# A change to a kernel

A Trainium2 kernel in raw Bass. Each change is traced through the code before it is run; then its result is given, and at the end why.

## The inputs

From the reference program:

~~~python
kernel_name = 'mk_prb_d2_jaxref_r8_e3fe69'
~~~

The reference program's inputs, by name, type and shape:

~~~text
L0_attn_x: float32 [8, 512, 128]
L0_attn_Wqkv: float32 [384, 128]
L0_attn_bqkv: float32 [384]
L0_attn_gq: float32 [128]
L0_attn_gk: float32 [128]
L0_attn_Wout: float32 [128, 128]
L0_attn_bout: float32 [128]
L0_attn_gout: float32 [128]
L0_ffn_weight: float32 [128, 128]
L0_ffn_bias: float32 [128]
L1_attn_key: float32 [256, 2, 128]
L1_attn_value: float32 [256, 2, 128]
L1_attn_mag_q: float32 []
L1_attn_dir_q: float32 [128, 128]
L1_attn_A_q: float32 [8, 128]
L1_attn_B_q: float32 [128, 8]
L1_attn_bias_q: float32 [128]
L1_attn_mag_v: float32 []
L1_attn_dir_v: float32 [128, 128]
L1_attn_A_v: float32 [8, 128]
L1_attn_B_v: float32 [128, 8]
L1_attn_bias_v: float32 [128]
L1_attn_k_w: float32 [128, 128]
L1_attn_k_b: float32 [128]
L1_attn_out_w: float32 [128, 128]
L1_attn_out_b: float32 [128]
L1_ffn_w_gate: float32 [16, 128]
L1_ffn_w1_e: float32 [16, 64, 128]
L1_ffn_w3_e: float32 [16, 64, 128]
L1_ffn_w2_e: float32 [16, 128, 64]
L1_ffn_w1_s: float32 [128, 128]
L1_ffn_w3_s: float32 [128, 128]
L1_ffn_w2_s: float32 [128, 128]
~~~

## The kernel

This version passes the check below. Parts that the changes do not touch are left out, as marked.

~~~python
from contextlib import ExitStack
import numpy as np
import concourse.bass as bass
from concourse import mybir
ALU = mybir.AluOpType
ACT = mybir.ActivationFunctionType
AX_X = mybir.AxisListType.X
F32 = mybir.dt.float32
F32R = mybir.dt.float32r
I32 = mybir.dt.int32
P = 128
NB, L, D = 8, 512, 128
NJ = L // P
NT = NB * NJ
H, HD = 16, 8
MXB = 32
NBLK = D // MXB
# ... lines 18 to 37 left out
NROOT = 5 * NJ
EXP_BITS = 0x7F800000
MARK = -2.0
def build(nc, d, out):
    with ExitStack() as ctx:
# ... lines 43 to 45 left out
        def sba(name, shape, dt=F32):
            return early.enter_context(nc.sbuf_tensor(name, shape, dt))
# ... lines 48 to 51 left out
        def bc(ap, axis, n):
            ap = ap.unsqueeze(axis)
            shape = list(ap.shape)
            shape[axis] = n
            return ap.to_broadcast(shape)
        def f32(ap):
            return ap.bitcast(F32)
        def after(eng, s, n):
            if isinstance(n, int) and n <= 0:
                return
            eng.wait_ge(s, n)
        x = sb("x", [P, NB, NJ, D])
        ident = sb("ident", [P, P])
        qkv2 = sb("qkv2", [P, NB, NJ, QKVG])
        xT_hi = sb("xT_hi", [P, NB, NJ, P], F32R)
        xT_lo = sb("xT_lo", [P, NB, NJ, P], F32R)
        w1_hi = sb("w1_hi", [P, FW], F32R)
        w1_lo = sb("w1_lo", [P, FW], F32R)
        w3_hi = sb("w3_hi", [P, FW], F32R)
        w3_lo = sb("w3_lo", [P, FW], F32R)
        w2 = sb("w2", [P, NS, D])
        wout2 = sb("wout2", [P, D])
        bout2 = sb("bout2", [P, 1])
        tri = sb("tri", [P, NG, NG])
        wraw = sb("wraw", [P, FW])
        rope_c = sba("rope_c", [P, NJ, 2, D])
        rope_s = sba("rope_s", [P, NJ, 2, D])
# ... lines 79 to 85 stand in the diff
        g_qk = sba("g_qk", [P, 2, D])
        g_out = sba("g_out", [P, D])
        headmask = sba("headmask", [P, D + H])
        wout = sba("wout", [P, D])
        wd = sba("wd", [P, D])
        wdT = sba("wdT", [P, D])
        wmx_s = sba("wmx_s", [P, 2, NBLK])
        ones_raw = sba("ones_raw", [P, P])
        ones2 = sba("ones2", [P, P], F32R)
        wmx, b_raw, b_hi = (qkv2[:, b].rearrange("p j f -> p (j f)") for b in range(NB - 3, NB))
        b_raw, b_hi = (t[0:2, 0:NBIAS] for t in (b_raw, b_hi))
        b_sel = sba("b_sel", [2, 2])
        bias2 = sba("bias2", [P, NBIAS], F32R)
        bias_qkv = bias2[:, 0:QKV]
        bias_out = bias2[:, QKV:QKV + D]
        bias_ffn = bias2[:, QKV + D:QKV + 2 * D]
# ... lines 102 to 114 left out
        root = sba("root", [P, 5, NROOT])
# ... lines 116 to 119 left out
        amax = sba("amax", [P, 3, NJ * NBLK])
        xd = sba("xd", [P, NJ, D])
        xdT = sba("xdT", [P, NJ, P])
        v_ext = sba("v_ext", [P, NJ, D + H])
        rope_ab = sba("rope_ab", [P, NJ, 2, D])
# ... lines 125 to 133 left out
        T0, T1, Q0, Q1, VK, ND0, ND1, Q2 = (
            bank(n) for n in ("T0", "T1", "Q0", "Q1", "VK", "ND0", "ND1", "Q2"))
        QB = (Q0, Q1)
        def tiles(b):
            return b[:, :].rearrange("p (j f) -> p j f", j=NJ)
# ... lines 139 to 172 left out
        stats1_ready, stats2_ready = sem("stats1_ready"), sem("stats2_ready")
        ln_value = sem("ln_value")
        rms_value = sem("rms_value")
        rooted = sem("rooted")
        rsqrt_step = sem("rsqrt_step")
        LNV, RSQ = 2, 5
        xn_ready = sem("xn_ready")
        xnT_ps = sem("xnT_ps")
        xnT_ready = sem("xnT_ready")
        mx_scale = sem("mx_scale")
        mx_y = sem("mx_y")
# ... lines 184 to 186 left out
        xdT_ps = sem("xdT_ps")
        xdT_ready = sem("xdT_ready")
        qkv_ps = sem("qkv_ps")
        qkv_act = sem("qkv_act")
        qkv_rope = sem("qkv_rope")
        rope_sum = sem("rope_sum")
# ... lines 193 to 204 left out
        ffn_ps = sem("ffn_ps")
# ... lines 206 to 280 left out
        STEPS = NB + 4
        DEPTH = 5
        def chunk(i, k):
            c = i - k
            return c if not isinstance(i, int) or 0 <= c < NB else None
        def run(i, k, part):
            c = chunk(i, k)
            if c is not None:
                part(c)
        LAST_L1 = NB - 3
        def run_next(i, k, part):
            c = chunk(i, k)
            if c is not None and not (isinstance(c, int) and c >= LAST_L1):
                part(c)
        def run_end(i, k, part):
            c = chunk(i, k)
            if isinstance(c, int) and c >= LAST_L1:
                part(c)
        def l1_bank(c, j):
            if isinstance(c, int) and c >= LAST_L1:
                return (Q2, Q0, Q1)[(NJ * (c - LAST_L1) + j) % 3]
            return Q2
        def pipeline(eng, step, last_step=None):
            for i in range(STEPS - 1):
                step(i)
            (last_step or step)(STEPS - 1)
        def at(i, n):
            return isinstance(i, int) and i == n
        def after_first(i):
            return not isinstance(i, int) or i > 0
        def before_last(i):
            return not isinstance(i, int) or i < STEPS - 1
        def upto(c):
            return min(c, NB) if isinstance(c, int) else c
# ... lines 315 to 318 left out
        def comb_bank(h):
            return (T0, Q2)[h]
        def side(half, s):
            return (half + s) % 2
        def follow(n, j, half):
            if isinstance(n, int) and n == NSLOT - 1:
                return None
            return (j, 1) if half == 0 else (j + 1, 0)
        def blocks(t):
            return t[:, :, :].rearrange("p j (g f) -> p (j g) f", f=MXB)
# ... lines 329 to 366 left out
        def exp_of(act):
            def run(n, half):
                act.wait_ge(s_sub, n + 1)
                after(act, pv_prod, TH * n)
                after(act, p_sum, 2 * n)
                act.activation(prob[:, :, :, :], scr[:, half], ACT.Exp, scale=SCALE).then_inc(p_ready, 1)
            return run
        @block.scalar
        def _(act):
# ... lines 376 to 382 left out
            def evac(dst, src, wait, free, signal, count=1):
                act.wait_ge(*wait)
                for f in free:
                    after(act, *f)
                act.activation(dst, src, ACT.Copy).then_inc(signal, count)
# ... lines 388 to 397 left out
            def vu_norm():
                act.wait_ge(vu_norm_ps, 1)
                act.activation(vu_n[:, 0, :], T1[:, 0:2], ACT.Sqrt).then_inc(vu_root, 1)
# ... lines 401 to 403 left out
            def weights_of_step(i):
                if at(i, 2):
                    vu_squares()
                if at(i, 3):
                    vu_norm()
                if at(i, 4):
                    high_part(wl1_hi[:, :], w_l1[:, :], wl1_scaled, 1, wl1_hi_ready)
                if at(i, STEPS - 3):
                    high_part(w1_hi[:, :], wraw[:, :], ld_w1, 32, w1_hi_ready)
            def load_w3():
                act.wait_ge(w1_ready, 1)
                act.dma_start(wraw[:, 0:FW - P], d["w3T"]).then_inc(ld_w3, 16)
                act.dma_start(wraw[:, FW - P:FW], d["w3sT"]).then_inc(ld_w3, 16)
            def normalise_tiles(dst, src, k, which):
                for j in which:
                    a = act.activation(dst[:, j, :], src[:, j, :], ACT.Identity, bias=shift[:, k, j:j + 1],
# ... lines 420 to 433 stand in the diff
            def attnT_evac(c):
                evac(attnT[:, :, :], tiles(T0), (attnT_ps, c + 1), [], attnT_ready)
            def xn2T_hi_evac(c):
                evac(xTs_hi[:, :, :], tiles(T1), (xn2T_ps, c + 1), [(xTs_free, c + 1)], xn2T_hi)
            def qkv_tile(j):
                def part(c):
                    q = QB[j % 2]
                    act.wait_ge(qkv_rope, NJ * c + j + 1)
                    if j == 0:
                        after(act, vk_ps, c)
                    for n in range(2):
                        act.activation(q[:, n * D:(n + 1) * D], q[:, n * D:(n + 1) * D], ACT.Square,
                                       accum_out=ss[:, 2 * j + n:2 * j + n + 1])
                    act.activation(v_ext[:, j, 0:D], q[:, 2 * D:QKV], ACT.Copy).then_inc(qkv_act, 1)
                return part
            def out_squares(c):
                act.wait_ge(out_ps, c + 1)
                for j in range(NJ):
                    a = act.activation(sq_dump[:, j, :], ND0[:, j * D:(j + 1) * D], ACT.Square,
                                       accum_out=ss[:, 2 * NJ + j:2 * NJ + j + 1])
                a.then_inc(out_sq, 1)
            def l1_tile(j):
# ... lines 456 to 487 stand in the diff
                run_end(i, 4, l1_tile(3))
                if at(i, 1):
                    evac(wdT[:, :], ND1[:, 0:P], (wdT_ps, 1), [], wdT_ready)
                if at(i, STEPS - 3):
                    load_w3()
            def sigmoid(h):
                act.wait_ge(l1_kept, NH * (h + 1))
                b = slice(TH * h, TH * h + TH)
                act.activation(sc[:, NH * h:NH * h + NH, :],
# ... lines 497 to 508 stand in the diff
                l1_tile(3)(NB - 2)
                xn2T_hi_evac(NB - 1)
                sigmoid(0)
                for j in range(NJ):
                    l1_tile(j)(NB - 1)
            weights_l0()
            pipeline(act, step, last_step)
            sigmoid(1)
            exp_done = exp_of(act)
            def combT_evac(h):
                act.wait_ge(combT_ps, h + 1)
                act.activation(combT[:, TH * h:TH * h + TH, :], tiles(comb_bank(h)), ACT.Copy)\
                    .then_inc(combT_ready, 1)
            combT_evac(0)
            def slot(n, j, half):
                for s in range(NS):
# ... lines 525 to 527 left out
                    else:
                        after(act, hid_ready, NS * n + s - 1)
# ... lines 530 to 533 left out
                    if at(n, 0) and s == COMB_SLICE:
                        combT_evac(1)
                    if s == 8:
                        evac(attT[:, :, :], tiles(Q2), (attT_ps, n + 1), [], attT_ready)
            def yT_evac(n):
                if isinstance(n, int) and n == 0:
                    return
                act.wait_ge(y_ps, NS * n)
                act.activation(yT[:, :, :], tiles(VK), ACT.Identity, bias=bout2[:, 0:1]).then_inc(yT_ready, 1)
# ... lines 543 to 546 left out
        def _(pool):
# ... lines 548 to 550 left out
            at = 0
            for name, w in (("bqkv", QKV), ("bout", D), ("bffn", D)):
                pool.dma_start(b_raw[:, at:at + w], d[name].partition_broadcast(2)).then_inc(ld_bias, 16)
                at += w
            pool.dma_start(b_raw[:, at:at + QKVG], d["bl1"].partition_broadcast(2)).then_inc(ld_bias, 16)
            for n, g in enumerate(("gq", "gk")):
                pool.dma_start(g_qk[:, n, :], d[g].partition_broadcast(P)).then_inc(ld_gain, 16)
            pool.dma_start(g_out[:, :], d["gout"].partition_broadcast(P)).then_inc(ld_gain, 16)
            pool.dma_start(A2[:, 0, :], d["A_q"]).then_inc(ld_dora, 16)
            pool.dma_start(A2[:, 1, :], d["A_v"]).then_inc(ld_dora, 16)
            pool.dma_start(B2[:, 0, :], d["B_qT"]).then_inc(ld_dora, 16)
            pool.dma_start(B2[:, 1, :], d["B_vT"]).then_inc(ld_dora, 16)
            pool.dma_start(dir2[:, 0, :], d["dir_qT"]).then_inc(ld_dora, 16)
            pool.dma_start(dir2[:, 1, :], d["dir_vT"]).then_inc(ld_dora, 16)
            pool.dma_start(mag2[:, 0:1], d["mag_q"].partition_broadcast(P)).then_inc(ld_dora, 16)
            pool.dma_start(mag2[:, 1:2], d["mag_v"].partition_broadcast(P)).then_inc(ld_dora, 16)
            pool.dma_start(w_l1[:, D:2 * D], d["k_wT"]).then_inc(ld_dora, 16)
            pool.dma_start(w_l1[:, QKV:QKVG], d["w_gateT"]).then_inc(ld_dora, 16)
# ... lines 569 to 575 stand in the diff
                pool.tensor_tensor(mxy[:, :, :], mxy[:, :, :], mxm[:, :, :], ALU.add).then_inc(mx_q, 1)
                pool.wait_ge(mx_q, 2 * c + 1)
                pool.tensor_tensor(mxy[:, :, :], mxy[:, :, :], mxm[:, :, :], ALU.subtract).then_inc(mx_q, 1)
                pool.wait_ge(mx_q, 2 * c + 2)
                after(pool, xdT_ps, c)
# ... lines 581 to 591 stand in the diff
                pool.tensor_tensor(x[:, c], x[:, c], l0_sum[:, :, :], ALU.add).then_inc(x1_ready, 1)
            def step(i):
                run(i, 1, mx_over_scale)
                run(i, 3, residual)
                run(i, 1, mx_round)
                run(i, 1, rope_add)
            pipeline(pool, step)
            def product_qk(n, t, j, half):
                after(pool, qk_red, TH * n + t - 1)
                settle(pool)
                pool.tensor_tensor(prod_qk[:, t % 2], bc(qkv2[:, TH * half + t, j, 0:D], 1, NB),
                                   qkv2[:, :, j, D:2 * D], ALU.mult).then_inc(qk_prod, 1)
            def products_pv(n, j):
                pool.wait_ge(p_ready, n + 1)
                for t in range(TH):
                    u = TH * n + t
                    after(pool, pv_red, u - 1)
                    settle(pool)
                    pool.tensor_tensor(
                        prod_pv[:, t % 2].rearrange("p (h e) b -> p b h e", e=HD),
                        bc(prob[:, t], 3, HD),
                        qkv2[:, :, j, 2 * D:QKV].rearrange("p b (h e) -> p b h e", e=HD),
                        ALU.mult).then_inc(pv_prod, 1)
# ... lines 615 to 622 left out
            def normalise(n):
# ... lines 624 to 626 left out
                pool.tensor_tensor(heads(att), heads(att), bc(psum_p[:, 1], 3, HD), ALU.mult)\
# ... lines 628 to 641 left out
        def _(pe):
            def transposes(bank_, src, n=NJ, rows=P, signal=None):
                for j in range(n):
                    t = pe.transpose(bank_[0:rows, j * P:(j + 1) * P], src(j), ident[:, :])
                t.then_inc(signal, 1)
# ... lines 647 to 652 left out
                pe.wait_ge(ld_w0, 48)
            def weights_l1():
                pe.wait_ge(wd_ready, 1)
                pe.transpose(ND1[:, 0:P], wd[:, :], ident[:, :]).then_inc(wdT_ps, 1)
                pe.wait_ge(ld_dora, 160)
                for n in range(2):
                    t = mm(ND0[:, n * D:(n + 1) * D], A2[:, n, :], B2[:, n, :], True, True)
                t.then_inc(vu_ps, 1)
            def vu_norm():
                pe.wait_ge(vu_sq_ready, 1)
                mm(T1[:, 0:2], ones_raw[:, :], vu_ss[:, :], True, True).then_inc(vu_norm_ps, 1)
            def xd_transposes(c):
                pe.wait_ge(xd_ready, c + 1)
                if at(c, 1):
                    pe.wait_ge(vu_root, 1)
                transposes(T1, lambda j: xd[:, j, :], signal=xdT_ps)
# ... lines 669 to 677 stand in the diff
                pe.wait_ge(qkv_act, NJ * c + NJ)
                pe.wait_ge(feat_ready, c + 1)
                for j in range(NJ):
                    t = mm(VK[:, 0:D + H], kf[:, j, :], v_ext[:, j, :], j == 0, j == NJ - 1)
                t.then_inc(vk_ps, 1)
            def xn2_transposes(i):
                def part(c):
                    pe.wait_ge(xn2_ready, 2 * c + 2)
                    pe.wait_ge(qfT_ready, upto(i - 1))
                    transposes(T1, lambda j: xn2[:, j, :], signal=xn2T_ps)
                return part
            def qkv_tile(j):
                def part(c):
                    q = QB[j % 2]
                    if j == 0:
                        pe.wait_ge(xnT_ready, c + 1)
                    after(pe, qkv_act, NJ * c + j - 1)
                    mm(q[:, 0:QKV], ones2[:, :], bias_qkv, True, False)
                    mm(q[:, 0:QKV], xnT[:, j, :], wqkv[:, :], False, True).then_inc(qkv_ps, 1)
                return part
            def numerators(c):
                pe.wait_ge(vk_ready, c + 1)
                pe.wait_ge(qfT_ready, c + 1)
                after(pe, proj_scaled, c)
# ... lines 702 to 705 left out
            def attn_transposes(i):
                def part(c):
                    pe.wait_ge(attn_ready, c + 1)
                    pe.wait_ge(xnT_ready, upto(i))
                    transposes(T0, lambda j: attn[:, j, :], signal=attnT_ps)
                return part
            def output_product(c):
                pe.wait_ge(attnT_ready, c + 1)
                mm(ND0[:, :], ones2[:, :], bc(bias_out, 1, NJ), True, False)
# ... lines 715 to 717 left out
            def ffn_product(c):
                pe.wait_ge(xdT_ready, c + 1)
                after(pe, l0_ready, c)
                if isinstance(c, int) and c == 0:
                    pe.wait_ge(wdT_ready, 1)
                mm(ND1[:, :], ones2[:, :], bc(bias_ffn, 1, NJ), True, False)
                for j in range(NJ):
                    t = mm(ND1[:, j * D:(j + 1) * D], xdT[:, j, :], wdT[:, :], False, j == NJ - 1)
                t.then_inc(ffn_ps, 1)
            def l1_tile(j):
                def part(c):
                    q = l1_bank(c, j)
                    if j == 0:
                        pe.wait_ge(xn2T_lo, c + 1)
                    if at(c, 0) and j == 0:
                        pe.wait_ge(wl1_ready, 1)
                    if isinstance(c, int) and c >= LAST_L1:
                        pe.wait_ge(l1_kept, max(NJ * c + j - 2, NJ * LAST_L1))
                        pe.wait_ge(qkv_act, NT)
                    elif j > 0:
                        pe.wait_ge(l1_kept, NJ * c + j)
                    mm(q[:, 0:QKVG], ones2[:, :], bias_l1, True, False)
                    mm(q[:, 0:QKVG], xTs_hi[:, j, :], wl1_hi[:, :], False, False)
                    mm(q[:, 0:QKVG], xTs_hi[:, j, :], wl1_lo[:, :], False, False)
# ... lines 742 to 758 stand in the diff
                run(i, 4, l1_tile(0))
                run(i, 2, output_product)
                run(i, 4, l1_tile(1))
                run_end(i, 4, l1_tile(2))
                run_end(i, 4, l1_tile(3))
                if at(i, 1):
                    weights_l1()
                if at(i, 2):
                    vu_norm()
            weights_l0()
            pipeline(pe, step)
            pe.wait_ge(xn2T_lo, NB)
            def comb_transposes(h):
                pe.wait_ge(comb2_ready, h + 1)
                transposes(comb_bank(h), lambda t: comb2[:, NJ * (TH * h + t):NJ * (TH * h + t + 1), :]
                           .rearrange("p j e -> p (j e)"), signal=combT_ps)
# ... lines 775 to 781 left out
            UB = (T0, T1)
            CB = (ND0, ND1)
            def down(n, s):
                pe.wait_ge(hid_ready, NS * n + s + 1)
                if s == 0:
                    after(pe, yT_ready, n)
                mm(VK[:, :], w2[:, s, :], hid[:, s % 3, :], s == 0, s == NS - 1).then_inc(y_ps, 1)
            def down_two_before(n, s):
                if s >= 2:
                    down(n, s - 2)
                elif not (isinstance(n, int) and n == 0):
# ... lines 793 to 795 left out
            def attention_transposes(n):
                pe.wait_ge(att_ready, n + 1)
                after(pe, fin_ready, n)
                transposes(Q2, lambda t: att[:, t, :], signal=attT_ps)
# ... lines 800 to 802 left out
            def output_transposes(n):
                if isinstance(n, int) and n == 0:
# ... lines 805 to 807 left out
                transposes(Q2, lambda t: yT[:, t, :], signal=yback_ps)
            def slot(n, j, half):
# ... lines 810 to 812 left out
                for s in range(NS):
                    w = slice(s * P, (s + 1) * P)
                    after(pe, sg_ready, NS * n + s - 1)
# ... lines 816 to 819 left out
                    after(pe, hid_ready, NS * n + s - 1)
# ... lines 821 to 827 left out
                    if at(n, 0) and s == COMB_SLICE:
# ... lines 829 to 831 left out
                    if s == NS - 1:
                        if at(n, 0):
                            pe.wait_ge(combT_ready, 2)
                        attention_transposes(n)
            slots(pe, slot)
            for s in range(2):
                down_two_before(NSLOT, s)
            output_transposes(NSLOT)
        @block.vector
        def _(dve):
            V = nc.vector
            def stats(k, signal):
                def part(c):
                    if k == 0 and isinstance(c, int):
                        dve.wait_ge(ld_x[min(c, 2)], 16)
                    if k == 1:
                        dve.wait_ge(x1_ready, c + 1)
                    for j in range(NJ):
                        t = V.bn_stats(bst[:, k, j, :], x[:, c, j, :])
# ... lines 851 to 863 stand in the diff
                run(i, 1, lambda c: dve.wait_ge(qkv_act, NJ * c + NJ))
                run(i, 2, lambda c: dve.wait_ge(out_sq, c + 1))
# ... lines 866 to 873 stand in the diff
                dve.wait_ge(rsqrt_step, at + 2)
                V.scalar_tensor_tensor(root[:, 3, :], root[:, 3, :], -0.5, root[:, 0, :], ALU.mult, ALU.mult)\
                    .then_inc(rsqrt_step, 1)
                dve.wait_ge(rsqrt_step, at + 3)
                V.scalar_tensor_tensor(root[:, 4, :], root[:, 3, :], 1.5, root[:, 2, :], ALU.add, ALU.mult)\
                    .then_inc(rsqrt_step, 1)
                dve.wait_ge(rsqrt_step, at + 4)
                V.scalar_tensor_tensor(shift[:, :, :], mv[:, :, :, 0], -1.0,
                                       root[:, 4, 0:2 * NJ].rearrange("p (n j) -> p n j", j=NJ),
                                       ALU.mult, ALU.mult).then_inc(rsqrt_step, 1)
            def weights_l0():
                k = [1]
                def done(ins):
                    ins.then_inc(w_step, 1)
                    k[0] += 1
                    dve.wait_ge(w_step, k[0])
                dve.wait_ge(ld_w0, 48)
                wb = wd[:, :].rearrange("p (g f) -> p g f", f=MXB)
                done(V.tensor_reduce(wmx_s[:, 0, :], wb, AX_X, ALU.max, apply_absolute_value=True))
                done(V.tensor_scalar(wmx_s[:, 0, :], wmx_s[:, 0, :], 1.0 / FP6_MAX, 1e-30, ALU.mult, ALU.max))
                done(V.reciprocal(wmx_s[:, 1, :], wmx_s[:, 0, :]))
                m0, m1, m2 = (wmx[:, n * D:(n + 1) * D] for n in range(3))
                grp = lambda a: a.rearrange("p (g f) -> p g f", f=MXB)
                done(V.tensor_tensor(grp(m0), wb, bc(wmx_s[:, 1, :], 2, MXB), ALU.mult))
                done(V.tensor_scalar(m1.bitcast(I32), m0.bitcast(I32), EXP_BITS, None, ALU.bitwise_and))
                done(V.tensor_scalar(m1, m1, 1.0, FP6_MAGIC, ALU.max, ALU.mult))
                done(V.tensor_tensor(m2, m0, m1, ALU.add))
                done(V.tensor_tensor(m2, m2, m1, ALU.subtract))
                V.tensor_tensor(wb, grp(m2), bc(wmx_s[:, 0, :], 2, MXB), ALU.mult).then_inc(wd_ready, 1)
# ... lines 903 to 905 left out
                V.scalar_tensor_tensor(bias2[0:2, :], b_raw, b_sel[:, 1:2], b_hi, ALU.mult, ALU.add)\
                    .then_inc(bias_ready, 1)
                return k[0]
            def rope_table(n):
# ... lines 910 to 914 left out
                gain = bc(g_qk[:, n, :], 1, NJ)
                V.tensor_tensor(rope_c[:, :, n, :], rope_c[:, :, 0, :], gain, ALU.mult)
                for r in range(2):
                    t = V.tensor_tensor(pr(rope_s[:, :, n, :])[:, :, :, r], pr(rope_s[:, :, 0, :])[:, :, :, r],
                                        pr(gain)[:, :, :, 1 - r], ALU.mult)
# ... lines 920 to 922 left out
            def vu_sum():
                dve.wait_ge(vu_ps, 1)
                dve.wait_ge(ld_dora, 160)
                for n in range(2):
                    V.tensor_tensor(w_l1[:, 2 * n * D:(2 * n + 1) * D], dir2[:, n, :], ND0[:, n * D:(n + 1) * D],
                                    ALU.add).then_inc(vu_ready, 1)
            def vu_scaled(k):
                dve.wait_ge(vu_root, 1)
                V.tensor_scalar(vu_n[:, 1, :], vu_n[:, 0, :], 1e-8, None, ALU.add).then_inc(w_step, 1)
                dve.wait_ge(w_step, k + 1)
                V.reciprocal(vu_n[:, 2, :], vu_n[:, 1, :]).then_inc(w_step, 1)
                dve.wait_ge(w_step, k + 2)
                V.tensor_tensor(vu_n[:, 3, :], vu_n[:, 2, :], mag2[:, :], ALU.mult).then_inc(w_step, 1)
                dve.wait_ge(w_step, k + 3)
                for n in range(2):
                    w = w_l1[:, 2 * n * D:(2 * n + 1) * D]
                    t = V.tensor_scalar(w, w, vu_n[:, 3, n:n + 1], None, ALU.mult)
                t.then_inc(wl1_scaled, 1)
            def low_part(dst, src, hi, hi_ready, ready):
                dve.wait_ge(hi_ready, 1)
                V.tensor_tensor(dst, src, f32(hi), ALU.subtract).then_inc(ready, 1)
            dve.wait_ge(ones_set, 2)
            V.tensor_copy(ones2[:, :], ones_raw[:, :]).then_inc(bias_ready, 1)
            V.memset(bst[:, :, :, :], 1.0)
            V.memset(root[:, :, :], 1.0)
# ... lines 948 to 961 stand in the diff
                V.tensor_scalar(amax[:, 1, :], amax[:, 0, :], 1.0 / FP6_MAX, 1e-30, ALU.mult, ALU.max)\
                    .then_inc(mx_scale, 1)
                dve.wait_ge(mx_scale, 3 * c + 2)
                V.reciprocal(amax[:, 2, :], amax[:, 1, :]).then_inc(mx_scale, 1)
            def mx_magic(c):
                dve.wait_ge(mx_y, c + 1)
                V.tensor_scalar(mxm[:, :, :].bitcast(I32), mxy[:, :, :].bitcast(I32), EXP_BITS, None,
                                ALU.bitwise_and).then_inc(mx_m, 1)
                dve.wait_ge(mx_m, 2 * c + 1)
                V.tensor_scalar(mxm[:, :, :], mxm[:, :, :], 1.0, FP6_MAGIC, ALU.max, ALU.mult)\
                    .then_inc(mx_m, 1)
            def rope_tile(j):
                def part(c):
                    q = QB[j % 2]
                    dve.wait_ge(qkv_ps, NJ * c + j + 1)
                    V.tensor_tensor(rope_a[:, j, :], q[:, 0:2 * D],
                                    rope_c[:, j].rearrange("p n f -> p (n f)"), ALU.mult)
                    V.tensor_tensor(pairs_of(rope_b[:, j, :]), pairs_of(q[:, 0:2 * D])[:, :, ::-1],
                                    pairs_of(rope_s[:, j].rearrange("p n f -> p (n f)")), ALU.mult)\
                        .then_inc(qkv_rope, 1)
                return part
# ... lines 983 to 989 stand in the diff
            def head_blocks(c):
                dve.wait_ge(vk_ps, c + 1)
                V.tensor_tensor(vk_bd[:, :], VK[:, 0:D + H], headmask[:, :], ALU.mult).then_inc(vk_ready, 1)
            def attention(c):
                dve.wait_ge(num_ps, c + 1)
                V.scalar_tensor_tensor(den[:, 0], bc(qk_norms(1)[:, :, 0], 2, H), DEN_EPS,
                                       VK[:, 256:256 + NJ * H].rearrange("p (j h) -> p j h", h=H),
                                       ALU.mult, ALU.add).then_inc(den_step, 1)
                dve.wait_ge(den_step, 2 * c + 1)
                V.reciprocal(den[:, 1], den[:, 0]).then_inc(den_step, 1)
                dve.wait_ge(den_step, 2 * c + 2)
                heads = lambda a: a.rearrange("p (t e) -> p t e", e=HD)
                V.tensor_tensor(heads(attn[:, :, :].rearrange("p j f -> p (j f)")), heads(ND0[:, :]),
                                bc(den[:, 1].rearrange("p j h -> p (j h)"), 2, HD), ALU.mult)\
                    .then_inc(attn_ready, 1)
            def projection_scaled(c):
                for j in range(NJ):
                    t = V.scalar_tensor_tensor(l0_sum[:, j, :], ND0[:, j * D:(j + 1) * D],
                                               root[:, 4, 4 * NJ + j:4 * NJ + j + 1], g_out[:, :],
                                               ALU.mult, ALU.mult)
                t.then_inc(proj_scaled, 1)
            def plus_ffn(c):
                dve.wait_ge(proj_scaled, c + 1)
                dve.wait_ge(ffn_ps, c + 1)
                V.tensor_tensor(l0_sum[:, :, :], l0_sum[:, :, :], tiles(ND1), ALU.add).then_inc(l0_ready, 1)
            def xn2T_lo_part(c):
                dve.wait_ge(xn2T_hi, c + 1)
# ... lines 1017 to 1035 stand in the diff
                    low_part(wl1_lo[:, :], w_l1[:, :], wl1_hi[:, :], wl1_hi_ready, wl1_ready)
                run(i, 2, head_blocks)
                run(i, 3, plus_ffn)
                if at(i, STEPS - 3):
                    low_part(w1_lo[:, :], wraw[:, :], w1_hi[:, :], w1_hi_ready, w1_ready)
                run(i, 1, rope_tile(0))
# ... lines 1042 to 1051 stand in the diff
                    rms_values(i)
                if at(i, 1):
                    vu_sum()
            def scores(n, t, half):
                u = TH * n + t
                dve.wait_ge(qk_prod, u + 1)
                if t == 0:
                    after(dve, p_ready, n - 1)
                V.tensor_reduce(scr[:, half, t], prod_qk[:, t % 2].rearrange("p b (h e) -> p b h e", e=HD), AX_X,
                                ALU.add).then_inc(qk_red, 1)
            def less_max(n, half):
                dve.wait_ge(qk_red, TH * n + TH)
                V.tensor_reduce(smax[:, :, :], scr[:, half].rearrange("p t b h -> p t h b"), AX_X, ALU.max)\
                    .then_inc(s_max, 1)
                dve.wait_ge(s_max, n + 1)
                V.tensor_tensor(scr[:, half], scr[:, half], bc(smax[:, :, :], 2, NB), ALU.subtract)\
                    .then_inc(s_sub, 1)
            def values(n, t):
                u = TH * n + t
                dve.wait_ge(pv_prod, u + 1)
                if t == 0:
                    after(dve, attT_ps, n)
                V.tensor_reduce(att[:, t], prod_pv[:, t % 2], AX_X, ALU.add)\
                    .then_inc(pv_red, 1)
            def sum_of_p(n):
                dve.wait_ge(p_ready, n + 1)
                after(dve, att_ready, n)
                V.tensor_reduce(psum_p[:, 0], prob[:, :, :, :].rearrange("p t b h -> p t h b"), AX_X, ALU.add)\
# ... lines 1080 to 1088 left out
            def route(h):
                tiles_of = slice(NH * h, NH * h + NH)
# ... lines 1091 to 1093 left out
                V.tensor_tensor(pairs[:, :, 0:3], s4[:, :, 0:3], s4[:, :, 1:4], ALU.add)
                V.tensor_tensor(pairs[:, :, 3:5], s4[:, :, 0:2], s4[:, :, 2:4], ALU.add)
                done(V.tensor_tensor(pairs[:, :, 5:6], s4[:, :, 0:1], s4[:, :, 3:4], ALU.add))
                done(V.tensor_reduce(gs[:, :], pairs[:, :, :], AX_X, ALU.max))
                gv = gs[:, :].rearrange("p (t g) -> p t g", g=NG)
                V.tensor_tensor(cmp_gt[:, :, :, :], bc(gv, 2, NG), bc(gv, 3, NG), ALU.is_gt)
                done(V.tensor_tensor(cmp_eq[:, :, :, :], bc(gv, 2, NG), bc(gv, 3, NG), ALU.is_equal))
                flat = lambda a: a[:, :, :, :].rearrange("p t g f -> p t (g f)")
                done(V.tensor_tensor(flat(cmp_eq), flat(cmp_eq),
                                     bc(tri[:, :, :].rearrange("p g f -> p (g f)"), 1, NH), ALU.mult))
                done(V.tensor_tensor(flat(cmp_gt), flat(cmp_gt), flat(cmp_eq), ALU.add))
                done(V.tensor_reduce(rank[:, :], cmp_gt[:, :, :, :].rearrange("p t g f -> p (t g) f"), AX_X, ALU.add))
                done(V.tensor_scalar(allowed[:, :], rank[:, :], float(TOPG), None, ALU.is_lt))
                V.tensor_scalar(minus1[:, :], allowed[:, :], -1.0, None, ALU.add)
                by_group = lambda a: a[:, :, :].rearrange("p t (g e) -> p (t g) e", e=EG)
                done(V.tensor_tensor(by_group(sa), s4, bc(allowed[:, :], 2, EG), ALU.mult))
                done(V.tensor_tensor(by_group(masked), by_group(sa), bc(minus1[:, :], 2, EG), ALU.add))
# ... lines 1111 to 1118 left out
                done(V.tensor_tensor(wsel[:, :, :], chosen[:, :, :], sa[:, :, :], ALU.mult))
                done(V.tensor_reduce(wsum[:, 0, :], wsel[:, :, :], AX_X, ALU.add))
                done(V.tensor_scalar(wsum[:, 1, :], wsum[:, 0, :], ROUTE_EPS, None, ALU.add))
                done(V.reciprocal(wsum[:, 2, :], wsum[:, 1, :]))
                done(V.tensor_tensor(wsel[:, :, :], wsel[:, :, :], bc(wsum[:, 2, :], 2, NE), ALU.mult))
# ... lines 1124 to 1133 left out
            UB = (T0, T1)
            CB = (ND0, ND1)
            def weighted(n, s, k):
                if s < NS - 1:
                    dve.wait_ge(sg_ready, NS * n + s + 1)
                    dve.wait_ge(c_ps, (NS - 1) * n + s + 1)
                    V.tensor_tensor(sgc[:, k, :], CB[k][:, :], sg[:, k, :], ALU.mult)\
                        .then_inc(sgc_ready, 1)
            def hidden(n, s, k):
# ... lines 1143 to 1147 left out
                after(dve, y_ps, NS * n + s - 2)
                src = sgc if s < NS - 1 else sg
                V.tensor_tensor(hid[:, s % 3, :], UB[k][:, :], src[:, k, :], ALU.mult)\
                    .then_inc(hid_ready, 1)
            def residual(n, j, half):
                dve.wait_ge(yback_ps, n + 1)
                dve.wait_ge(fin_free, n + 1)
                V.tensor_tensor(fin[:, half], x[:, TH * half:TH * half + TH, j, :], tiles(Q2), ALU.add)\
                    .then_inc(fin_ready, 1)
            def slot(n, j, half):
                first = isinstance(n, int) and n == 0
# ... lines 1159 to 1226 left out
~~~

## The check

Each version is built for the chip and then run in the instruction-level simulator with its race detector on. The run must end, and the outputs must be finite and agree with the reference within bounds. A version can fail by a data race, a semaphore race, a deadlock, NaN or inf, wrong values, a read of memory that it has not written, or a refusal by the build. The simulator fills memory that was never written with NaN and refuses most reads of bytes that still belong to an earlier tile. The race detector takes semaphore waits and drains, with what follows from them, as order. Queue order serves between TensorE's matmuls and transposes, except in the row-tile case below; on another engine it does not order a compute instruction's write after an earlier compute instruction's read, whatever the distance. It also counts as data races, when nothing orders them, two engines on one PSUM bank and 32-partition quadrant, reads included; two matmuls from different row tiles of one tiling mode into one bank and quadrant; and two Pool instructions in which different Q7 cores both read or both write the same 16 partitions, the cores being counted from each operand's start partition. A wait on an engine's compute instruction covers its earlier compute instructions. Most reads of SBUF or PSUM bytes last written under another tensor's name are refused, padding included.

## Change 1, to the kernel above

~~~diff
--- before.py
+++ after.py
@@ -79,7 +79,7 @@
         wqkv = sba("wqkv", [P, QKV])
         rope_a = sba("rope_a", [P, NJ, 2 * D])
         rope_b = sba("rope_b", [P, NJ, 2 * D])
-        xn = sba("xn", [P, NJ, D])
+        xn = sba("xn", [P, 2, NJ, D])
         xnT = sba("xnT", [P, NJ, P])
         mxy = sba("mxy", [P, NJ, D])
         mxm = sba("mxm", [P, NJ, D])
@@ -420,14 +420,14 @@
                                        scale=root[:, 4, k * NJ + j:k * NJ + j + 1])
                 return a
             def xn_tiles(c):
-                after(act, mx_y, c)
-                normalise_tiles(xn, x[:, c], 0, range(NJ)).then_inc(xn_ready, 1)
+                after(act, mx_y, c - 1)
+                normalise_tiles(xn[:, c % 2], x[:, c], 0, range(NJ)).then_inc(xn_ready, 1)
             def xn2_tiles(half):
                 return lambda c: normalise_tiles(xn2, x[:, c], 1, (2 * half, 2 * half + 1)).then_inc(xn2_ready, 1)
             def xnT_evac(c):
                 evac(xnT[:, :, :], tiles(T0), (xnT_ps, c + 1), [], xnT_ready)
             def xdT_evac(c):
-                evac(xdT[:, :, :], tiles(T1), (xdT_ps, c + 1), [], xdT_ready)
+                evac(xdT[:, :, :], tiles(T1), (xdT_ps, c + 1), [(ffn_ps, c)], xdT_ready)
             def qfT_evac(c):
                 act.wait_ge(qfT_ps, c + 1)
                 act.activation(qfT[:, :, :], tiles(T1), ACT.Relu).then_inc(qfT_ready, 1)
@@ -456,32 +456,35 @@
                 def part(c):
                     evac(qkv2[:, c, j, :], l1_bank(c, j)[:, 0:QKVG], (l1_ps, NJ * c + j + 1), [], l1_kept)
                 return part
+            def norms_rooted(i):
+                act.wait_ge(ln_value, LNV * (i + 1))
+                act.wait_ge(rms_value, i + 1)
+                act.activation(root[:, 1, :], root[:, 0, :], ACT.Sqrt).then_inc(rooted, 1)
             def step(i):
-                if after_first(i):
-                    act.wait_ge(ln_value, LNV * i)
-                    act.wait_ge(rms_value, i)
-                    act.activation(root[:, 1, :], root[:, 0, :], ACT.Sqrt).then_inc(rooted, 1)
+                norms_rooted(i)
+                weights_of_step(i)
+                run(i, 1, xnT_evac)
+                run(i, 2, xdT_evac)
                 run_next(i, 5, l1_tile(2))
-                weights_of_step(i)
-                if after_first(i):
-                    act.wait_ge(rsqrt_step, RSQ * i)
-                run(i, 1, xn_tiles)
-                run_next(i, 5, l1_tile(3))
-                run(i, 2, xdT_evac)
-                run(i, 1, xnT_evac)
-                run(i, 2, qfT_evac)
+                act.wait_ge(rsqrt_step, RSQ * (i + 1))
                 run(i, 4, xn2_tiles(0))
                 run(i, 4, xn2_tiles(1))
+                run_next(i, 5, l1_tile(3))
+                run(i, 2, qfT_evac)
+                if i == 0:
+                    xn_tiles(0)
                 run(i, 1, qkv_tile(0))
                 run(i, 1, qkv_tile(1))
+                if i > 0:
+                    run(i, 0, xn_tiles)
                 run(i, 4, xn2T_hi_evac)
+                run(i, 1, qkv_tile(2))
                 run(i, 2, attnT_evac)
-                run(i, 1, qkv_tile(2))
-                if isinstance(i, int) and i == STEPS - 2:
+                if i == STEPS - 2:
                     high_part(w3_hi[:, :], wraw[:, :], ld_w3, 32, w3_hi_ready)
                     return
+                run(i, 1, qkv_tile(3))
                 run(i, 4, l1_tile(0))
-                run(i, 1, qkv_tile(3))
                 run(i, 2, out_squares)
                 run(i, 4, l1_tile(1))
                 run_end(i, 4, l1_tile(2))
@@ -497,12 +500,10 @@
                                qkv2[:, b, :, QKV:QKVG].rearrange("p b j e -> p (b j) e"),
                                ACT.Sigmoid).then_inc(r_sig, 1)
             def last_step(i):
-                act.wait_ge(ln_value, LNV * i)
-                act.wait_ge(rms_value, i)
-                act.activation(root[:, 1, :], root[:, 0, :], ACT.Sqrt).then_inc(rooted, 1)
+                norms_rooted(i)
                 l1_tile(0)(NB - 2)
                 l1_tile(1)(NB - 2)
-                act.wait_ge(rsqrt_step, RSQ * i)
+                act.wait_ge(rsqrt_step, RSQ * (i + 1))
                 xn2_tiles(0)(NB - 1)
                 xn2_tiles(1)(NB - 1)
                 l1_tile(2)(NB - 2)
@@ -569,7 +570,7 @@
             def mx_over_scale(c):
                 pool.wait_ge(xn_ready, c + 1)
                 pool.wait_ge(mx_scale, 3 * c + 3)
-                pool.tensor_tensor(blocks(mxy), blocks(xn), bc(amax[:, 2, :], 2, MXB), ALU.mult)\
+                pool.tensor_tensor(blocks(mxy), blocks(xn[:, c % 2]), bc(amax[:, 2, :], 2, MXB), ALU.mult)\
                     .then_inc(mx_y, 1)
             def mx_round(c):
                 pool.wait_ge(mx_m, 2 * c + 2)
@@ -581,11 +582,13 @@
                 pool.tensor_tensor(blocks(xd), blocks(mxy), bc(amax[:, 1, :], 2, MXB), ALU.mult)\
                     .then_inc(xd_ready, 1)
             def rope_add(c):
-                pool.wait_ge(qkv_rope, NJ * c + NJ)
                 after(pool, feat_ready, c)
                 after(pool, qfT_ps, c)
-                pool.tensor_tensor(rope_ab[:, :, :, :].rearrange("p j n f -> p j (n f)"), rope_a[:, :, :],
-                                   rope_b[:, :, :], ALU.add).then_inc(rope_sum, 1)
+                for h in range(2):
+                    js = slice(2 * h, 2 * h + 2)
+                    pool.wait_ge(qkv_rope, NJ * c + 2 * h + 2)
+                    pool.tensor_tensor(rope_ab[:, js].rearrange("p j n f -> p j (n f)"), rope_a[:, js, :],
+                                       rope_b[:, js, :], ALU.add).then_inc(rope_sum, 1)
             def residual(c):
                 pool.wait_ge(l0_ready, c + 1)
                 settle(pool)
@@ -669,9 +672,9 @@
             def xn_transposes(c):
                 pe.wait_ge(xn_ready, c + 1)
                 after(pe, attnT_ready, c - 1)
-                transposes(T0, lambda j: xn[:, j, :], signal=xnT_ps)
+                transposes(T0, lambda j: xn[:, c % 2, j, :], signal=xnT_ps)
             def qf_transposes(c):
-                pe.wait_ge(rope_sum, c + 1)
+                pe.wait_ge(rope_sum, 2 * c + 2)
                 pe.wait_ge(xdT_ready, c + 1)
                 transposes(T1, lambda j: rope_ab[:, j, 0, :], signal=qfT_ps)
             def value_product(c):
@@ -742,17 +745,17 @@
                     mm(q[:, 0:QKVG], xTs_lo[:, j, :], wl1_hi[:, :], False, True).then_inc(l1_ps, 1)
                 return part
             def step(i):
+                run(i, 1, xn_transposes)
+                run(i, 3, ffn_product)
+                run(i, 2, xd_transposes)
                 run_next(i, 5, l1_tile(2))
-                run(i, 3, ffn_product)
+                run(i, 1, qkv_tile(0))
+                run(i, 2, qf_transposes)
                 run_next(i, 5, l1_tile(3))
-                run(i, 2, xd_transposes)
-                run(i, 1, xn_transposes)
-                run(i, 2, qf_transposes)
+                run(i, 1, qkv_tile(1))
                 run(i, 2, value_product)
-                run(i, 1, qkv_tile(0))
-                run(i, 1, qkv_tile(1))
+                run(i, 4, xn2_transposes(i))
                 run(i, 2, numerators)
-                run(i, 4, xn2_transposes(i))
                 run(i, 1, qkv_tile(2))
                 run(i, 1, qkv_tile(3))
                 run(i, 2, attn_transposes(i))
@@ -851,13 +854,13 @@
                     t.then_inc(signal, 1)
                 return part
             def ln_values(i):
-                run(i, 0, lambda c: dve.wait_ge(stats1_ready, c + 1))
+                run(i, -1, lambda c: dve.wait_ge(stats1_ready, c + 1))
                 run(i, 3, lambda c: dve.wait_ge(stats2_ready, c + 1))
                 for k in range(2):
                     for j in range(NJ):
                         t = V.bn_aggr(mv[:, k, j, :], bst[:, k, j, :])
                 t.then_inc(ln_value, 1)
-                dve.wait_ge(ln_value, LNV * i + 1)
+                dve.wait_ge(ln_value, LNV * (i + 1) + 1)
                 V.tensor_scalar(root[:, 0, 0:2 * NJ].rearrange("p (n j) -> p n j", j=NJ), mv[:, :, :, 1], LN_EPS,
                                 None, ALU.add).then_inc(ln_value, 1)
             def rms_values(i):
@@ -866,8 +869,8 @@
                 V.tensor_scalar(root[:, 0, 2 * NJ:NROOT], ss[:, :], 1.0 / D, RMS_EPS, ALU.mult, ALU.add)\
                     .then_inc(rms_value, 1)
             def rsqrt(i):
-                at = RSQ * (i - 1)
-                dve.wait_ge(rooted, i)
+                at = RSQ * i
+                dve.wait_ge(rooted, i + 1)
                 V.reciprocal(root[:, 2, :], root[:, 1, :]).then_inc(rsqrt_step, 1)
                 dve.wait_ge(rsqrt_step, at + 1)
                 V.tensor_tensor(root[:, 3, :], root[:, 2, :], root[:, 2, :], ALU.mult).then_inc(rsqrt_step, 1)
@@ -948,14 +951,14 @@
             V.memset(ss[:, :], 1.0).then_inc(w_step, 1)
             dve.wait_ge(w_step, 1)
             stats(0, stats1_ready)(0)
-            ln_values(0)
-            rms_values(0)
+            ln_values(-1)
+            rms_values(-1)
             k_l0 = weights_l0()
             def pairs_of(ap):
                 return ap.rearrange("p (f r) -> p f r", r=2)
             def mx_maxima(c):
                 dve.wait_ge(xn_ready, c + 1)
-                V.tensor_reduce(amax[:, 0, :], blocks(xn), AX_X, ALU.max, apply_absolute_value=True)\
+                V.tensor_reduce(amax[:, 0, :], blocks(xn[:, c % 2]), AX_X, ALU.max, apply_absolute_value=True)\
                     .then_inc(mx_scale, 1)
             def mx_scales(c):
                 dve.wait_ge(mx_scale, 3 * c + 1)
@@ -983,7 +986,7 @@
             def qk_norms(r):
                 return root[:, r, 2 * NJ:4 * NJ].rearrange("p (j n) -> p j n", n=2)
             def features(c):
-                dve.wait_ge(rope_sum, c + 1)
+                dve.wait_ge(rope_sum, 2 * c + 2)
                 V.scalar_tensor_tensor(kf[:, :, :], rope_ab[:, :, 1, :], 0.0,
                                        bc(qk_norms(4)[:, :, 1], 2, D), ALU.max, ALU.mult)\
                     .then_inc(feat_ready, 1)
@@ -1017,19 +1020,17 @@
                 V.tensor_tensor(xTs_lo[:, :, :], tiles(T1), f32(xTs_hi[:, :, :]), ALU.subtract)\
                     .then_inc(xn2T_lo, 1)
             def step(i):
-                if at(i, 0):
-                    return
+                run(i, 1, mx_maxima)
                 rsqrt(i)
-                if at(i, 1):
+                if i == 0:
                     rope_table(1)
                     rope_table(0)
                 if at(i, STEPS - 1):
                     low_part(w3_lo[:, :], wraw[:, :], w3_hi[:, :], w3_hi_ready, w3_ready)
+                run(i, 2, features)
                 run(i, 3, projection_scaled)
-                run(i, 2, features)
                 if at(i, 3):
                     vu_scaled(k_l0)
-                run(i, 1, mx_maxima)
                 run(i, 1, mx_scales)
                 if at(i, 4):
                     dve.wait_ge(wl1_scaled, 1)
@@ -1042,10 +1043,10 @@
                 run(i, 1, rope_tile(1))
                 run(i, 1, mx_magic)
                 run(i, 2, attention)
-                run(i, 4, xn2T_lo_part)
                 run(i, 1, rope_tile(2))
                 run(i, 1, rope_tile(3))
-                run(i, 0, stats(0, stats1_ready))
+                run(i, 4, xn2T_lo_part)
+                run(i, -1, stats(0, stats1_ready))
                 run(i, 3, stats(1, stats2_ready))
                 if before_last(i):
                     ln_values(i)
~~~

### Trace

1. Hunks in order.
- `xn` becomes `[P, 2, NJ, D]`, which adds 2048 bytes per partition.
- ACT `xn_tiles` uses half `c % 2` and waits `mx_y >= c - 1`. `xdT_evac` gains `(ffn_ps, c)`.
- ACT `step` now runs the root at every step, moves `xn_tiles` to offset 0 and reorders the evacuations of T0, T1 and Q2.
- `last_step` waits are re-based by one.
- Pool reads `xn[:, c % 2]`. `rope_add` splits in two, and `rope_sum` counts 2 per chunk.
- PE transposes `xn[:, c % 2, j, :]`, waits `rope_sum >= 2c+2` and reorders its step.
- DVE: `ln_values` looks at offset -1, `rsqrt` is re-based, the prologue uses -1, `mx_maxima` and `features` move earlier, `xn2T_lo_part` moves later, and `stats(0)` moves to offset -1.

2. Do the norm counts agree? `ln_values(-1)` waits `stats1_ready >= 1` and then `ln_value >= LNV*0+1`, leaving 2. `rms_values(-1)` has no chunk to wait for and leaves 1. ACT step 0 waits 2 and 1. DVE step 0 waits `rooted >= 1` and takes `rsqrt_step` to 5, and ACT waits 5. Step 5 waits `ln_value` 12, from runs -1 to 4. At step 11 DVE has done runs -1 to 10, so 24 and 12, and `rsqrt(11)` ends at 60, which is `RSQ * 12`. The counts close.

3. Do the values arrive for the right chunk? `xn_tiles(c)` at step c uses `rsqrt(c)`, fed by `ln_values(c-1)`, which waits for `stats1_ready >= c+1`. `stats(0)(c)` is issued at step c-1 (chunk 0 in the prologue). `features(c)` at step c+2 uses `rms_values(c+1)`, which waits `qkv_act >= 4c+4`. `projection_scaled(c)` uses `rms_values(c+2)`, which waits `out_sq >= c+1`. `xn2_tiles(c)` at step c+4 uses `ln_values(c+3)`. All are right. The unused columns start from the memsets of `ss`, `root` and `bst`.

4. Is any of `bst`, `mv`, `root`, `shift` overwritten under a reader? `stats(0)` at step i follows the wait `ln_value >= LNV*i+1` of the previous `ln_values`, which covers its `bn_aggr` reads. `bn_aggr` writes `mv` after the last `rsqrt` read. Steps 0 to 6 wait on `stats1_ready` and steps 3 to 10 on `stats2_ready`, both later DVE instructions, so that read is covered. `root[:, 0]` is rewritten after `rooted >= i+1`. `root[:, 4]` and `shift` are rewritten after `rooted >= i+2`, an ACT instruction behind `xn_tiles(i)` and `xn2_tiles`. Closed.

5. Is the `xn` half free? For chunk 5, half 1 was read for chunk 3. `after(act, mx_y, 4)` covers `mx_over_scale(3)`, which itself waited `mx_scale >= 12`, so `mx_maxima(3)` is covered. The PE read is covered by `xnT_evac(3)` at ACT step 4, which waits `xnT_ps >= 4`, before `xn_tiles(5)` at step 5. Chunks 0 and 1 wait for nothing and have no earlier reader. Each reader waits `xn_ready >= c+1`.

6. `mx_maxima` now precedes `features`. Is the MX scratch still protected? `amax[:, 0]` was last read before `mx_scale >= 3(c-1)+2`, already waited. `amax[:, 1]` is written by `mx_scales(c)`, while Pool reads it for `xd` of c-1. The Pool `rope_add(c-1)` stands behind that read, and `features(c-1)` waits `rope_sum >= 2c` before `mx_scales(c)`. The same chain, ending in Pool's wait `mx_scale >= 3c+3`, orders Pool's own rewrite of `mxy` after its last read. This depends on `mx_scales` staying behind `features`, which the new list keeps.

7. Does the split `rope_add` race? The first half waits `qkv_rope >= 4c+2` and reads tiles 0 and 1; the second waits 4c+4. Both consumers wait 2c+2. `rope_ab` is protected by `feat_ready` and `qfT_ps` at c. `rope_a` and `rope_b` are next written after `features(c)` at DVE step c+2, ahead of `rope_tile(0)`. All operands start at partition 0, so no two Q7 cores share partitions.

8. T0: `xn_transposes(c)` waits `attnT_ready >= c-1`, the evacuation of chunk c-2 in the step before. `attn_transposes` waits `xnT_ready >= upto(i)`, given by `xnT_evac(i-1)`. `xnT` itself is rewritten after `xnT_ps`, which covers the PE reads of `qkv_tile(3)(c-1)`.

9. T1 order is xd, qf, xn2. `qf_transposes` waits `xdT_ready`, `xn2_transposes` waits `qfT_ready >= i-1`, and the next xd follows `l1_tile(0)`, which waited `xn2T_lo`. In steps without xn2, `numerators` waits `qfT_ready`. The `vu_norm` product into T1 is followed by `vu_root` before `xd_transposes(1)`. The later DVE place of `xn2T_lo_part` keeps this. `xdT` is free because ffn precedes xd on PE, and `ffn_ps >= c` also says so.

10. VK, ND0, ND1, `l0_sum`: `value_product` follows the previous `attn_transposes`, which waited `attn_ready`, hence the VK reads. `numerators` waits `proj_scaled`. `projection_scaled(c)` overwrites `l0_sum` after `stats(1)(c-1)` waited `x1_ready`. ND1 is guarded by `l0_ready`. `xTs_hi` is rewritten after `xn2T_ps`, behind `l1_tile(3)` of the chunk before.

11. Can step 6 deadlock? ACT: root, `xnT_evac(5)`, `xdT_evac(4)`, l1 tile 2. PE gives these from `xn_ready` 6 (ACT step 5), `l0_ready` 3, `xd_ready` 5 (Pool step 5) and `l1_kept`. DVE: `mx_maxima(5)` has `xn_ready` 6, and `rsqrt` has `rooted` 7. PE qkv tiles 0 and 1 need only earlier `qkv_act`, so `value_product(4)` runs and satisfies ACT's `vk_ps >= 5` and DVE `head_blocks`. PE l1 tile 3 needs ACT's tile 2. `xn2_transposes` needs ACT `xn2_tiles`, behind the wait on DVE's `rsqrt_step`, and `qfT_evac`, whose input PE has issued. `numerators` feeds `attention`. PE qkv tile 3 needs `qkv_act` 22, from ACT tiles 0 and 1. DVE rope tiles 2 and 3 then finish, and `xn2T_lo_part` releases PE l1 tile 0. Pool needs `l0_ready`, `mx_m`, `feat_ready` 5 and `qfT_ps` 5, all available. No cycle. The producer of `xTs_free` is left out.

12. First and last trips: at step 0 ACT reaches `xn_tiles(0)` once and the second call is barred by `i > 0`. DVE runs `rope_table` there; its waits are left out. At step 10 ACT returns before l1 tiles, as PE chunk 6 is served by `last_step`. PE tile 2 of chunk 6 needs `l1_kept` 24, and tile 3 needs 25, given by `l1_tile(0)(NB - 2)`. At step 9, chunk 5 needs `l1_kept >= 20`, given by chunk 4 earlier in the same step.

13. Shapes: `blocks(xn[:, c % 2])` receives `[P, NJ, D]`, and `rope_ab[:, js]` gives `[P, 2, 2, D]`, merged to match `rope_a[:, js, :]`. The allocation grows by 2 KiB; the total cannot be formed, and how later tensors overlay the early ones is left out.

14. No fault is found in the printed lines. The riskiest new access is ACT writing `xn[:, c % 2]` a step early, closed by `after(act, mx_y, c - 1)` together with the `xnT_ps` wait in `xnT_evac`. The left-out overlay and `xTs_free` keep some doubt. The forecast is a pass.

Verdict before the run: it passes the check (chance of passing: 80 in 100).

### Result

The version passed the check. It also gave the right result on a Trainium2 chip.

## Why change 1 passed

A near version deadlocked:

~~~text
DeadlockException: Deadlock detected!
simulate(): machine quiescent with 24 timeline(s) still parked — deadlock:
  core 0 I-1422: parked on SemWait { wait: SyncWait { sync_type: semaphore, id: 129, ant_name: Some("vu_root"), wait_mode: sem_ge_imm, wait_value: Some(1), wait_reg: None }, receive_overhead_ns: 29 }
  core 0 I-267: parked on SemWait { wait: SyncWait { sync_type: semaphore, id: 151, ant_name: Some("xdT_ps"), wait_mode: sem_ge_imm, wait_value: Some(2), wait_reg: None }, receive_overhead_ns: 8 }
[cut]
~~~

From that version to this one:

~~~diff
--- before.py
+++ after.py
@@ -428,5 +428,5 @@
                 evac(xnT[:, :, :], tiles(T0), (xnT_ps, c + 1), [], xnT_ready)
             def xdT_evac(c):
-                evac(xdT[:, :, :], tiles(T1), (xdT_ps, c + 1), [], xdT_ready)
+                evac(xdT[:, :, :], tiles(T1), (xdT_ps, c + 1), [(ffn_ps, c)], xdT_ready)
             def qfT_evac(c):
                 act.wait_ge(qfT_ps, c + 1)
@@ -463,8 +463,8 @@
             def step(i):
                 norms_rooted(i)
+                weights_of_step(i)
                 run(i, 1, xnT_evac)
                 run(i, 2, xdT_evac)
                 run_next(i, 5, l1_tile(2))
-                weights_of_step(i)
                 act.wait_ge(rsqrt_step, RSQ * (i + 1))
                 run(i, 4, xn2_tiles(0))
@@ -747,6 +747,6 @@
             def step(i):
                 run(i, 1, xn_transposes)
+                run(i, 3, ffn_product)
                 run(i, 2, xd_transposes)
-                run(i, 3, ffn_product)
                 run_next(i, 5, l1_tile(2))
                 run(i, 1, qkv_tile(0))
~~~

The start-up steps were the likeliest place to break. At `i = 3` PE runs `xd_transposes(1)`, which waits `vu_root >= 1`. Only ACT's `vu_norm`, called by `weights_of_step(3)`, raises it. In the same step ACT runs `xdT_evac(1)`, which waits `xdT_ps >= 2`, the increment of that very transpose. The passing version puts `weights_of_step(i)` before `run(i, 2, xdT_evac)`. `vu_norm` itself needs `vu_norm_ps`. PE produces that at the end of step 2, so ACT can raise `vu_root` first.

The near version had `weights_of_step(i)` after `xdT_evac` and `l1_tile(2)`. ACT then stands at `xdT_ps >= 2` before it can issue the square root, while PE stands at `vu_root >= 1`. The message prints both waits with these values. It names no engines. The wait on `xdT_ps` fits ACT by the code. The `vu_root` wait is likely PE's, though DVE's `vu_scaled` has the same wait. The kernel before the change was safe because `weights_of_step(i)` also stood ahead of `xdT_evac`.

The deciding rule comes from the code: an in-order instruction stream cannot pass its own wait, so an increment needed to satisfy it must stand earlier. The chip result is a pass. No chip run of the near version is shown.

The trace in hindsight. The forecast was right, but the hazard that the near version exposes was not closed. Step 9 says "followed by `vu_root` before `xd_transposes(1)`" for the reuse of T1, without placing ACT's `vu_norm` against `xdT_evac(1)`. Step 11 tests deadlock at step 6 only; the special case is step 3.

Step 11 is false in "PE qkv tiles 0 and 1 need only earlier `qkv_act`": tile 0 of chunk 5 also waits `xnT_ready >= 6`. ACT's `xnT_evac(5)` meets that.

The counts in steps 2, 5 and 12 recount correctly, except that the 20 which step 12 gives for chunk 5 holds for tiles 0 to 2 only: tile 3 needs `l1_kept >= 21`, given by ACT's `l1_tile(0)` of chunk 5 in the same step. The doubts over left-out lines in steps 11 to 14, the `xTs_free` producer, the `rope_table` waits and the overlay, are settled for this run by the pass.

To carry over. When the order of a pipelined step changes, trace each one-time start-up action in the step where it runs: the engine that must raise its semaphore must not first wait for work that another engine holds back for that semaphore.
